# A change to a kernel

A Trainium2 kernel in raw Bass. Each change is traced through the code before it is run; then its result is given, and at the end why.

## The inputs

From the reference program:

~~~python
kernel_name = 'mk_xattn_seq_d4_seqx_r8_04a61a'
~~~

The reference program's inputs, by name, type and shape:

~~~text
x: float32 [16, 128, 256]
ctx_2048: float32 [16, 128, 256]
mask_Bx1x2048_bf1: bool [16, 1, 256]
mask_1x1xSxS2_fc1: float32 [1, 1, 128, 128]
mask_Bx1xSxS2_ff1: float32 [16, 1, 128, 128]
L0_xattn_ln1_scale: float32 [256]
L0_xattn_ln1_offset: float32 [256]
L0_xattn_wq1: float32 [256, 2048]
L0_xattn_bq1: float32 [2048]
L0_xattn_wk1: float32 [256, 2048]
L0_xattn_bk1: float32 [2048]
L0_xattn_wv1: float32 [256, 2048]
L0_xattn_bv1: float32 [2048]
L0_xattn_wo1: float32 [2048, 256]
L0_xattn_bo1: float32 [256]
L0_xattn_bias_k1: float32 [1, 1, 16, 128]
L0_xattn_bias_v1: float32 [1, 1, 16, 128]
L0_xattn_ln2_scale: float32 [256]
L0_xattn_ln2_offset: float32 [256]
L0_xattn_wq2: float32 [256, 2048]
L0_xattn_bq2: float32 [2048]
L0_xattn_wk2: float32 [256, 2048]
L0_xattn_bk2: float32 [2048]
L0_xattn_wv2: float32 [256, 2048]
L0_xattn_bv2: float32 [2048]
L0_xattn_wo2: float32 [2048, 256]
L0_xattn_bo2: float32 [256]
L0_xattn_bias_k2: float32 [1, 1, 16, 128]
L0_xattn_bias_v2: float32 [1, 1, 16, 128]
L0_xattn_ln_mlp_scale: float32 [256]
L0_xattn_ln_mlp_offset: float32 [256]
L0_xattn_w_fc1: float32 [256, 1024]
L0_xattn_b_fc1: float32 [1024]
L0_xattn_w_fc2: float32 [1024, 256]
L0_xattn_b_fc2: float32 [256]
L1_xattn_Wq: float32 [128, 128]
L1_xattn_bq: float32 [128]
L1_xattn_Wk: float32 [128, 128]
L1_xattn_bk: float32 [128]
L1_xattn_Wv: float32 [128, 128]
L1_xattn_bv: float32 [128]
L2_xattn_ln1_s: float32 [256]
L2_xattn_ln1_b: float32 [256]
L2_xattn_w_qkv: float32 [256, 768]
L2_xattn_b_qkv: float32 [768]
L2_xattn_w_ao: float32 [256, 256]
L2_xattn_b_ao: float32 [256]
L2_xattn_ln2_s: float32 [256]
L2_xattn_ln2_b: float32 [256]
L2_xattn_w_q: float32 [256, 256]
L2_xattn_b_q: float32 [256]
L2_xattn_w_kv: float32 [256, 512]
L2_xattn_b_kv: float32 [512]
L2_xattn_w_co: float32 [256, 256]
L2_xattn_b_co: float32 [256]
L2_xattn_ln3_s: float32 [256]
L2_xattn_ln3_b: float32 [256]
L2_xattn_w1: float32 [256, 1024]
L2_xattn_b1: float32 [1024]
L2_xattn_w2: float32 [1024, 256]
L2_xattn_b2: float32 [256]
L3_xattn_Wq: float32 [128, 128]
L3_xattn_Wk: float32 [128, 128]
L3_xattn_Wv: float32 [128, 128]
L3_xattn_Wo: float32 [128, 128]
L3_xattn_ln_q_g: float32 [128]
L3_xattn_ln_q_b: float32 [128]
L3_xattn_ln_kv_g: float32 [128]
L3_xattn_ln_kv_b: float32 [128]
L3_xattn_ffn_ln_g: float32 [128]
L3_xattn_ffn_ln_b: float32 [128]
L3_xattn_W1: float32 [128, 256]
L3_xattn_b1: float32 [256]
L3_xattn_W2: float32 [256, 128]
L3_xattn_b2: float32 [128]
~~~

## The kernel

This version passes the check below. Parts that the changes do not touch are left out, as marked.

~~~python
from contextlib import ExitStack
import numpy as np
import concourse.bass as bass
from concourse import mybir
from concourse.alu_op_type import AluOpType as ALU
F32 = mybir.dt.float32
F32R = mybir.dt.float32r
I32 = mybir.dt.int32
U8 = mybir.dt.uint8
ACT = mybir.ActivationFunctionType
X_AXIS = mybir.AxisListType.X
P = 128
B = 16
D = 256
DC = D // P
EPS = 1e-5
BANK = 512
H0 = 16
PAIRS = H0 // 2
GROUP = 4
GROUPS = B // GROUP
# ... lines 22 to 28 left out
ROUNDS = B // SLOTS
HN = 16
# ... lines 31 to 33 left out
PACK = 4
PACKS = HN // PACK
STEPS = HN // PACK
QUAD = P // PACK
UNITS = D // P
SHIFT = 3 * QUAD
HALF_HEADS = HN // 2
# ... lines 41 to 43 left out
        self.sums, self.mean_var, self.rstd, self.shifted, self.work = sums, mean_var, rstd, shifted, work
class FeedForward:
    def __init__(self, sem):
        self.chain = sem("ff_chain")
        self.rows_normed = sem("ff_rows_normed")
        self.turned = sem("ff_turned")
# ... lines 50 to 54 left out
class FeedForward3:
    def __init__(self, sem):
        self.chain = sem("ff3_chain")
        self.x_copied = sem("ff3_x_copied")
        self.turned = sem("ff3_turned")
        self.rows_normed = sem("ff3_rows_normed")
# ... lines 61 to 65 left out
class Masked:
    def __init__(self, sem, name):
# ... lines 68 to 72 left out
        self.rows_normed = sem(f"{name}_rows_normed")
        self.turned = sem(f"{name}_turned")
# ... lines 75 to 78 left out
        self.spread = sem(f"{name}_spread")
# ... lines 80 to 84 left out
        self.exp_ready = sem(f"{name}_exp_ready")
        self.probs_turned = sem(f"{name}_probs_turned")
        self.probs_copied = sem(f"{name}_probs_copied")
        self.sums = sem(f"{name}_sums")
        self.sums_copied = sem(f"{name}_sums_copied")
        self.sums_turned = sem(f"{name}_sums_turned")
# ... lines 91 to 95 left out
class Packed:
    def __init__(self, sem, name):
        self.prep_chain = [sem(f"{name}_prep_chain{k}") for k in range(2)]
# ... lines 99 to 107 left out
        self.q_low = sem(f"{name}_q_low")
        self.k_low = sem(f"{name}_k_low")
        self.spread = sem(f"{name}_spread")
# ... lines 111 to 114 left out
        self.max_turned = sem(f"{name}_max_turned")
        self.max_high = sem(f"{name}_max_high")
        self.max_low = sem(f"{name}_max_low")
        self.max_moved = sem(f"{name}_max_moved")
        self.shifted = sem(f"{name}_shifted")
        self.exp_ready = sem(f"{name}_exp_ready")
        self.sums = sem(f"{name}_sums")
        self.sums_copied = sem(f"{name}_sums_copied")
        self.sums_turned = sem(f"{name}_sums_turned")
        self.heads_taken = sem(f"{name}_heads_taken")
        self.result = sem(f"{name}_result")
        self.x_added = sem(f"{name}_x_added")
class Schedule:
    def __init__(self, turned, q, q_side, k, v):
# ... lines 129 to 134 stand in the diff
        self.engine, self.sem, self.base, self.steps = engine, sem, base, 0
    def mark(self, instruction):
        self.steps += 1
        instruction.then_inc(self.sem, 1)
    def join(self):
        self.engine.wait_ge(self.sem, self.base + self.steps)
    def link(self, instruction):
        self.mark(instruction)
        self.join()
NEWTON = 3 * 3
def inverse_root(dve, chain, out, var, shifted, work, guess=True, newton=range(NEWTON)):
    if guess:
        chain.link(dve.tensor_scalar(shifted, var, EPS, None, ALU.add))
        chain.link(dve.tensor_scalar(out.bitcast(I32), shifted.bitcast(I32), -0.5, 1597463007.0,
                                     ALU.mult, ALU.add))
    for k in newton:
        if k % 3 == 0:
            chain.link(dve.scalar_tensor_tensor(work, out, -0.5, out, ALU.mult, ALU.mult))
        elif k % 3 == 1:
            chain.link(dve.tensor_tensor(work, work, shifted, ALU.mult))
        else:
            chain.link(dve.scalar_tensor_tensor(out, work, 1.5, out, ALU.add, ALU.mult))
def row_statistics(dve, chain, rows, stats, idle):
# ... lines 158 to 161 left out
    dve.sem_inc(idle, 1)
# ... lines 163 to 197 left out
def after(engine, sem, count):
    if not isinstance(count, int) or count > 0:
        engine.wait_ge(sem, count)
# ... lines 201 to 203 left out
def program(nc, t, out, outer):
    def sem(name):
        return outer.enter_context(nc.semaphore(name))
    def sbuf(scope, name, shape, dtype=F32):
        return scope.enter_context(nc.sbuf_tensor(name, shape, dtype))
    bank = [outer.enter_context(nc.psum_tensor(f"bank{k}", [P, BANK], F32)) for k in range(8)]
    x = sbuf(outer, "x", [P, B, D])
    zero = sbuf(outer, "zero", [P, 1])
    ident = sbuf(outer, "ident", [P, P])
    norm_rows = sbuf(outer, "norm_rows", [P, SLOTS, D])
    stats = Statistics(
        sums=sbuf(outer, "stat_sums", [P, 4, 6]), mean_var=sbuf(outer, "mean_var", [P, 4, 2]),
        rstd=sbuf(outer, "rstd", [P, 4]), shifted=sbuf(outer, "stat_shifted", [P, 4]),
        work=sbuf(outer, "stat_work", [P, 4]))
# ... lines 218 to 253 left out
    with ExitStack() as scope1:
# ... lines 255 to 263 left out
        probs_t = [sbuf(scope1, f"probs_t{k}", [P, BANK]) for k in range(8)]
# ... lines 265 to 268 left out
        part_of_head = sbuf(scope1, "part_of_head", [P, PACK])
        wq_packed = sbuf(scope1, "wq_packed", [P, PACKS, PACK, QUAD])
        wk_packed = sbuf(scope1, "wk_packed", [P, PACKS, PACK, QUAD])
        q_packed = [sbuf(scope1, f"q_packed{u}", [P, PACKS, D], F32R) for u in range(SLOTS)]
        k_packed = [sbuf(scope1, f"k_packed{u}", [P, PACKS, D], F32R) for u in range(SLOTS)]
        keys_in = [sbuf(scope1, f"keys_in{u}", [P, D]) for u in range(SLOTS)]
        sums_copy = sbuf(scope1, "sums_copy", [P, PACKS, D])
# ... lines 276 to 305 left out
        with ExitStack() as scope_spread:
            q_spread = [sbuf(scope_spread, f"q_spread{u}", [P, HN, D], F32R) for u in range(SLOTS)]
# ... lines 308 to 325 left out
    idle = sem("idle")
# ... lines 327 to 336 left out
    rows_normed = sem("rows_normed")
# ... lines 338 to 351 left out
    exp_ready = sem("exp_ready")
# ... lines 353 to 361 left out
    later_loaded = sem("later_loaded")
    weights2_loaded = sem("weights2_loaded")
    attention2_loaded = sem("attention2_loaded")
    masks_ready = sem("masks_ready")
    masks_turned = sem("masks_turned")
    head_steps = sem("head_steps")
    setup_chain = sem("setup_chain")
    std_ready = sem("std_ready")
    out_stored = sem("out_stored")
    result_ready = sem("result_ready")
    ff = FeedForward(sem)
    ff3 = FeedForward3(sem)
    pk = Packed(sem, "pk")
# ... lines 375 to 380 stand in the diff
    pk.heads_copied = sem("pk_heads_copied")
    packed_ready = sem("packed_ready")
    score_bank = [bank[0], bank[1]]
    turn_bank = [bank[2], bank[3]]
    project_bank = [bank[0], bank[1]]
    wide_scores = [bank[2], bank[3]]
    wide_heads = [bank[4], bank[5]]
    wide_turned = bank[6]
    out_bank = bank[7]
    head_scores = [bank[0], bank[1], bank[2]]
    shifted_bank = [bank[3], bank[4]]
    sum_bank = bank[5][:, 0:D]
    spare = bank[5][:, D:2 * D]
# ... lines 394 to 444 left out
    def _(pe):
# ... lines 446 to 460 left out
        def turn_normed(layer, g):
            r = GROUPS * layer + g
            pe.wait_ge(rows_normed, GROUP * (r + 1))
# ... lines 464 to 476 left out
        def pairs(layer):
# ... lines 478 to 480 left out
            def project(gg, k, pair, piece):
                kind, half = piece // 2, piece % 2
                slot, n = k // GROUPS % 2, k % GROUPS
# ... lines 484 to 508 left out
            def window(g, k, pair, core, carry, following):
                gg = g + PAIRS * GROUPS * layer
                for b in range(GROUP):
                    ss = GROUP * gg + b
                    if core:
# ... lines 514 to 516 left out
                        if carry or layer or b >= 2:
                            pe.wait_ge(exp_ready, ss - 1)
# ... lines 519 to 544 left out
                    if b >= 2 and core or b < 2 and carry:
                        a = (b - 2) % GROUP
                        slot = (k if b >= 2 else k - 1) // GROUPS % 2
# ... lines 548 to 559 left out
        def feed_forward(which, weights_loaded):
            s = ff
            def turn(r):
                pe.wait_ge(s.rows_normed, SLOTS * (r + 1))
# ... lines 564 to 567 left out
                last.then_inc(s.turned, 1)
# ... lines 569 to 586 left out
            first = ROUNDS * which
# ... lines 588 to 593 left out
        def packed_window(third, prepare, finish, values, at):
            s = pk
            def window(b, u, core, carry, following, ahead, further, next_turn, ahead_turn):
                n = b + B * third
                def turn_maxima(m, half, source):
                    pe.wait_ge(s.max_ready, HN * m + HALF_HEADS * (half + 1))
# ... lines 600 to 609 left out
                def turn_sums(unit):
                    pe.wait_ge(s.sums_copied, PACKS * n)
                    if unit and third:
                        pe.wait_ge(s.heads_taken, UNITS * (n - 1) + 1)
                    elif following:
                        pe.wait_ge(s.k_low, 2 * (n + 1) + 1 + max(unit, third))
                    elif unit or third:
                        pe.wait_ge(s.x_added, n - 1)
                    elif core:
                        pe.wait_ge(s.v_ready, n + 1)
                    else:
                        pe.wait_ge(s.heads_taken, UNITS * (n - 1))
                    for g in range(PACKS):
                        last = pe.transpose(side[max(unit, third)][:, g * P:(g + 1) * P], sums_copy[:, g, unit * P:(unit + 1) * P],
                                            ident[:, :])
                    last.then_inc(s.sums_turned, 1)
                for j in range(HN):
                    if core:
                        if j % HALF_HEADS == 0:
                            pe.wait_ge(s.max_moved, 32 * (2 * n + j // HALF_HEADS + 1))
                        after(pe, s.exp_ready, HN * n + j - 1)
                        for c in range(UNITS):
                            last = pe.matmul(shifted_bank[j % 2][:, c * D:(c + 1) * D], k_packed[u][:, j // PACK, c * P:(c + 1) * P],
                                             q_spread[u][:, j, :], start=True, stop=True)
                        last.then_inc(s.shifted, 1)
# ... lines 635 to 642 stand in the diff
                                             q_spread[1 - u][:, j, unit * P:(unit + 1) * P], k_packed[1 - u][:, j // PACK, :],
                                             start=True, stop=True)
                        last.then_inc(s.scores, 1)
                    if j % PACK == 1 and (j > 1 and core or j == 1 and carry):
                        g = (j - 5) // PACK if j > 1 else PACKS - 1
                        v = vn[u] if j > 1 else vn[1 - u]
                        if g == 0:
                            pe.wait_ge(s.v_ready, n + 1)
                        pe.wait_ge(s.exp_ready, HN * n + j - 1)
                        after(pe, s.sums_copied, PACKS * n + j // PACK - 1)
                        if j == 5:
                            pe.wait_ge(s.max_low, 2 * n + 2)
                        if j == 9 and third and carry:
                            pe.wait_ge(s.heads_copied, n - B)
                        if j == 13 and following:
                            pe.wait_ge(s.max_low, 2 * (n + 1) + 1)
                        for c in range(UNITS):
                            for m in range(PACK):
                                last = pe.matmul(sum_bank[m * QUAD:(m + 1) * QUAD, :], v[:, c, PACK * g + m, :],
                                                 probs_t[(PACK * g + m) % 8][:, c * D:(c + 1) * D], start=c == 0, stop=c == UNITS - 1)
                        last.then_inc(s.sums, 1)
                    if core and j == MAXIMA_TURNED[1]:
                        if carry:
                            pe.wait_ge(s.sums_copied, PACKS * n)
# ... lines 667 to 673 left out
                    if following and j == MAXIMA_TURNED[0]:
                        if core:
                            pe.wait_ge(s.sums_copied, PACKS * n + 2)
                        turn_maxima(n + 1, 0, maxima[1 - u])
                    if ahead and j == at.q[0]:
# ... lines 679 to 682 left out
                        elif carry:
                            pe.wait_ge(s.heads_taken, UNITS * (n - 1) + 1)
# ... lines 685 to 695 left out
                    if following and j == at.v:
                        if ahead and not third:
                            pe.wait_ge(s.q_low, 2 * (n + 2) + 1)
                        elif carry:
                            pe.wait_ge(s.heads_taken, UNITS * n)
# ... lines 701 to 706 left out
                    if ahead and j == at.k[0]:
# ... lines 708 to 710 left out
                        elif not third:
                            pe.wait_ge(s.q_low, 2 * (n + 2) + 1)
                        project("k", 0, 0)
                    if ahead and j == at.k[1]:
                        pe.wait_ge(s.q_low, 2 * (n + 2) + (1 if third else 2))
                        project("k", 1, 1)
            over_steps(pe, window)
        def layer1():
# ... lines 719 to 727 left out
            def prepare(b, n, j, core, following, ahead):
                pass
            def finish(n, j, core, following):
                if j == 9:
                    pe.wait_ge(s.heads_taken, UNITS * n)
# ... lines 733 to 738 left out
        def layer2(cross):
            s = n2
            pe.wait_ge(attention2_loaded, loads2_count)
            def window(b, u, core, carry, following, ahead, further, next_turn, ahead_turn):
                n = b + B * cross
                for j in range(STEPS):
                    g = STEPS * n + j
                    turns = j >= 2 and core or j < 2 and carry
                    if core:
                        if j == 0:
                            pe.wait_ge(s.qk_ready, n + 1)
                        pe.wait_ge(s.spread, g + 1)
# ... lines 751 to 753 left out
                    if turns:
                        pe.wait_ge(s.exp_ready, g - 1)
# ... lines 756 to 814 left out
        def layer3():
            s = pk
            pe.wait_ge(packed_ready, 2)
            def prepare(b, n, j, core, following, ahead):
                if ahead and j == 1:
                    pe.wait_ge(s.placed, 2 * (b + 3))
                    if following:
                        pe.wait_ge(s.q_low, 2 * (n + 1) + 2)
                    for k in range(4):
                        last = pe.transpose(side[0][:, k * P:(k + 1) * P], placed_packed[:, k // 2, k % 2 * P:(k % 2 + 1) * P],
                                            ident[:, :])
                    last.then_inc(s.turned, 1)
                if ahead and j == 9:
                    pe.wait_ge(s.rows_normed, b + 3)
                    for k in range(4):
                        last = pe.transpose(side[0][:, k * P:(k + 1) * P], norm_packed[:, k // 2, k % 2 * P:(k % 2 + 1) * P],
                                            ident[:, :])
                    last.then_inc(s.turned_back, 1)
# ... lines 833 to 888 left out
    def _(act):
# ... lines 890 to 894 left out
        def split_normed(layer, g):
# ... lines 896 to 905 left out
            for c in range(DC):
                act.wait_ge(normed_ready, DC * r + c + 1)
                act.activation(normed_high[:, c, g * TOK:(g + 1) * TOK], normed[:, c, :], ACT.Copy).then_inc(normed_high_ready, 1)
# ... lines 909 to 915 left out
        def pairs(layer):
            def copy_keys(gg, k, h):
                slot, n = k // GROUPS % 2, k % GROUPS
# ... lines 919 to 922 left out
                act.activation(keys[:, h, :, 0:P], project_bank[h][:, :].rearrange("p (b k) -> p b k", b=GROUP), ACT.Identity,
                               bias=columns[slot][:, 1, h:h + 1]).then_inc(k_copied, 1)
            def window(g, k, pair, core, carry, following):
                gg = g + PAIRS * GROUPS * layer
                for b in range(GROUP):
# ... lines 928 to 934 left out
                    if core:
                        act.wait_ge(max_ready, ss + 1)
                        for h in range(2):
                            last = act.activation(probs0[:, b, h, :], wide_scores[b % 2][:, h * KEYS0:(h + 1) * KEYS0], ACT.Exp,
                                                  bias=neg_max0[:, b, h:h + 1], accum_out=sums0[:, b, h:h + 1])
                        last.then_inc(exp_ready, 1)
                    if turns:
                        slot = (k if b else k - 1) // GROUPS % 2
                        act.wait_ge(heads_ready, ss)
                        for h in range(2):
                            last = act.activation(heads_high[:, h, a, :], wide_heads[a % 2][:, h * P:(h + 1) * P], ACT.Identity,
                                                  bias=columns[slot][:, 3, h:h + 1])
# ... lines 947 to 950 left out
        def feed_forward(which, norm, function):
            s = ff
            def scale(r):
                act.wait_ge(s.turned, r + 1)
# ... lines 955 to 957 left out
            def gelus(r, more):
                for f in range(F0 // P):
                    act.wait_ge(s.up_ready, F0 // P // 2 * r + f // 2 + 1)
                    act.activation(hidden[:, f, :], bank[1 + f // 2][:, (f % 2) * D:(f % 2 + 1) * D], function,
                                   bias=b_up[:, which, f:f + 1]).then_inc(s.hidden_ready, 1)
                if more:
                    scale(r + 1)
            first = ROUNDS * which
            scale(first)
            with act.Fori(0, ROUNDS - 1) as i:
                gelus(first + i, True)
            gelus(first + ROUNDS - 1, False)
        def packed_window(third, prepare, finish, q_bias, k_bias, at):
            s = pk
            def high(name, m, half, slot):
                projected, target, bias, ready = ((s.q_projected, q_packed[slot], q_bias, s.q_high) if name == "q" else
                                                  (s.k_projected, k_packed[slot], k_bias, s.k_high))
                bank = at.q_side[half] if name == "q" else half
                act.wait_ge(projected, 2 * m + half + 1)
                if bias is None:
                    last = act.activation(target[0:SHIFT, 2 * half:2 * half + 2, :],
                                          side[bank][0:SHIFT, :].rearrange("p (g d) -> p g d", g=2), ACT.Copy)
                else:
                    for k in range(2):
                        g = 2 * half + k
                        last = act.activation(target[0:SHIFT, g, :], side[bank][0:SHIFT, k * D:(k + 1) * D], ACT.Identity,
                                              bias=bias[0:SHIFT, g:g + 1])
                last.then_inc(ready, 1)
            def window(b, u, core, carry, following, ahead, further, next_turn, ahead_turn):
                n = b + B * third
# ... lines 988 to 1004 stand in the diff
                        high("q", n + 2, 0, u)
                    if ahead and j == at.q[1] + 1:
                        high("q", n + 2, 1, u)
                    if ahead and j == at.k[0] + 1:
                        high("k", n + 2, 0, u)
            over_steps(act, window)
        def layer1():
            s = pk
            act.wait_ge(packed_ready, 1)
            def prepare(b, u, j):
                pass
            def finish(b, n, j):
                if j == 10:
                    act.wait_ge(s.result, n)
                    act.sem_inc(idle, 1)
                    act.activation(mean_t[:, ds(b - 1, 1), :].rearrange("p a d -> p (a d)"), side[1][:, 0:D], ACT.Copy)
                    act.activation(std_t[:, ds(b - 1, 1), :].rearrange("p a d -> p (a d)"), side[1][:, D:2 * D], ACT.Relu)\
                       .then_inc(s.x_added, 1)
            packed_window(0, prepare, finish, bq1, bias1[:, 1, :], SCHEDULE1)
            act.wait_ge(s.x_added, B)
            act.activation(std_t[:, :, :], std_t[:, :, :], ACT.Sqrt).then_inc(std_ready, 1)
        def layer2(cross):
            s = n2
            norm = 3 + cross
            def window(b, u, core, carry, following, ahead, further, next_turn, ahead_turn):
                n = b + B * cross
                for j in range(STEPS):
                    g = STEPS * n + j
                    turns = j >= 2 and core or j < 2 and carry
                    if following and j == 1:
                        act.wait_ge(s.projected, n + 2)
                        for c in range(DC):
                            act.activation(qn[1 - u][:, c * P:(c + 1) * P], aux[1][:, c * P:(c + 1) * P], ACT.Identity,
                                           bias=b_q2[:, cross, c:c + 1], scale=SCALE2)
# ... lines 1039 to 1042 left out
                    if turns:
                        act.wait_ge(s.probs_turned, g - 1)
                        after(act, s.sums, g - 3)
                        act.activation(probs_t[j % 2][:, :], turn_bank[0][:, :], ACT.Copy).then_inc(s.probs_copied, 1)
                    if carry and j == 3:
                        act.wait_ge(s.heads_turned, n)
                        act.activation(heads_t[0][:, :], aux[2][:, 0:D], ACT.Copy).then_inc(s.heads_copied, 1)
                    if j >= 1 and core or j == 0 and carry:
# ... lines 1051 to 1055 left out
                        last.then_inc(s.exp_ready, 1)
                    if turns:
                        act.wait_ge(s.sums, g - 1)
                        act.activation(sums_copy[:, (j - 2) % STEPS, 0:P], step_sums[j % 2][:, 0:P], ACT.Copy).then_inc(s.sums_copied, 1)
                    if ahead and j == 3:
                        act.wait_ge(s.turned, n + 3)
                        for c in range(DC):
                            last = act.activation(rows_t[u][:, c, :], aux[0][:, c * P:(c + 1) * P], ACT.Identity,
                                                  bias=norm_offset[:, norm, c:c + 1], scale=norm_scale[:, norm, c:c + 1])
# ... lines 1065 to 1068 left out
        def layer3():
            s = pk
            def prepare(b, u, j):
                if j == 10:
                    act.wait_ge(s.turned_back, b + 3)
                    act.sem_inc(idle, 1)
                    act.activation(x[:, ds(b + 2, 1), :].rearrange("p a d -> p (a d)"), side[0][:, 0:D], ACT.Identity,
                                   bias=ln3[:, 1:2], scale=ln3[:, 0:1])
                    act.activation(keys_in[u][:, :], side[0][:, D:2 * D], ACT.Identity,
                                   bias=ln3[:, 3:4], scale=ln3[:, 2:3]).then_inc(s.in_ready, 1)
            def finish(b, n, j):
                if j == 8:
                    act.wait_ge(s.heads_turned, b)
                    act.activation(heads_t[0][:, :], spare[:, :], ACT.Copy).then_inc(s.heads_copied, 1)
            packed_window(1, prepare, finish, None, None, SCHEDULE3)
        def feed_forward3():
            s = ff3
            def copy(i):
                after(act, s.turned, i)
                act.sem_inc(idle, 1)
                act.activation(rows3[:, :, :], x[:, ds(SLOTS * i, SLOTS), :], ACT.Copy).then_inc(s.x_copied, 1)
            def hidden_layer(i, more):
# ... lines 1091 to 1093 left out
                act.activation(hidden3_in[:, :], bank[1][:, :], ACT.Identity, bias=ln3[:, 5:6], scale=ln3[:, 4:5]).then_inc(s.in_ready, 1)
                for f in range(2):
                    act.wait_ge(s.up_ready, 2 * i + f + 1)
                    act.activation(hidden3[:, f, :], bank[2 + f][:, :], ACT.Gelu, bias=b3_up[:, f:f + 1]).then_inc(s.hidden_ready, 1)
            act.wait_ge(pk.x_added, 2 * B)
# ... lines 1099 to 1113 left out
    def _(dve):
# ... lines 1115 to 1122 left out
        def norm_two(chain, i, sem_ready):
# ... lines 1124 to 1126 left out
            dve.sem_inc(idle, 1)
# ... lines 1128 to 1136 left out
        NORM_TWO = 2 * SLOTS + 11
# ... lines 1138 to 1158 left out
        def norm_and_split(layer):
# ... lines 1160 to 1170 left out
            dve.wait_ge(rows_normed, B * (layer + 1))
            Chain(dve, split_chain, NORM_GROUP * GROUPS * (layer + 1) + layer).link(
                dve.tensor_tensor(x[:, :, :], x[:, :, :], row_bias[:, layer:layer + 1, :].broadcast_to([P, B, D]), ALU.add))
        def pairs(layer):
            def copy_queries(gg, k, h):
                slot = k // GROUPS % 2
# ... lines 1177 to 1179 left out
            def copy_values(gg, k, half):
                slot = k // GROUPS % 2
                dve.wait_ge(v_ready, 2 * gg + half + 1)
                dve.tensor_tensor(v0[k % 2][:, 2 * half:2 * half + 2, :], project_bank[half][:, :].rearrange("p (b d) -> p b d", b=2),
                                  value_bias[slot][:, :, :].broadcast_to([P, 2, D]), ALU.add).then_inc(v_copied, 1)
            def window(g, k, pair, core, carry, following):
                gg = g + PAIRS * GROUPS * layer
                for b in range(GROUP):
                    ss = GROUP * gg + b
                    if core:
# ... lines 1190 to 1193 left out
                        dve.wait_ge(exp_ready, ss + 1)
# ... lines 1195 to 1203 left out
                    if b > 0 and core or b == 0 and carry:
                        a, slot = (b - 1) % GROUP, (k if b else k - 1) // GROUPS % 2
# ... lines 1206 to 1211 left out
                    if b == 3 and core or b == 1 and carry:
                        done = 2 * gg + b // 2
                        n, half = (k if b == 3 else k - 1) % GROUPS, 1 - b // 2
                        rows = x[:, GROUP * n + 2 * half:GROUP * n + 2 * half + 2, :]
                        dve.wait_ge(out_ready, done)
                        dve.wait_ge(x_added, done - 8 + ADD_CREDIT)
                        dve.tensor_tensor(rows, rows, out_bank[:, :].rearrange("p (b d) -> p b d", b=2), ALU.add).then_inc(x_added, 1)
# ... lines 1219 to 1224 left out
        def feed_forward(which, bias):
            s = ff
            steps = NORM_TWO + 1
            first = ROUNDS * which
            def norm(i):
# ... lines 1230 to 1232 left out
                dve.sem_inc(idle, 1)
                norm_two(chain, i, s.rows_normed)
                dve.wait_ge(s.rows_normed, SLOTS * (r + 1))
                add_row_bias(chain, i, bias)
                chain.join()
            def add(i):
                dve.wait_ge(s.down_ready, first + i + 1)
# ... lines 1240 to 1247 left out
            dve.wait_ge(s.x_added, first + ROUNDS)
# ... lines 1249 to 1256 left out
        def packed_window(third, prepare, finish, values, q_bias, k_bias, at):
            s = pk
            def low(name, m, half, slot):
                high, target, bias, quad, ready = ((s.q_high, q_packed[slot], q_bias, 2, s.q_low) if name == "q" else
# ... lines 1261 to 1263 left out
                packs = slice(2 * half, 2 * half + 2)
# ... lines 1265 to 1273 left out
            def split_maxima(m, half, early):
                k = 2 * m + half + 1
                turned = spare[0:HALF_HEADS * UNITS, half * P:(half + 1) * P]
                if early:
                    dve.wait_ge(s.max_turned, k)
                    dve.tensor_copy(max_high[half][:, :], turned).then_inc(s.max_high, 1)
                else:
                    dve.wait_ge(s.max_high, k)
                    dve.tensor_tensor(max_low[half][:, :], turned, max_high[half][:, :].bitcast(F32), ALU.subtract).then_inc(s.max_low, 1)
            def window(b, u, core, carry, following, ahead, further, next_turn, ahead_turn):
                n = b + B * third
                for j in range(HN):
                    def split(early):
                        if core and j == MAXIMA_TURNED[1] + 1:
                            split_maxima(n, 1, early)
                        if following and j == MAXIMA_TURNED[0] + 1:
                            split_maxima(n + 1, 0, early)
                    split(True)
                    if following and j == 1:
                        low("k", n + 1, 1, 1 - u)
                    if carry:
# ... lines 1295 to 1306 stand in the diff
                        finish(b, n, j, False)
                    if ahead:
                        prepare(b + 2, n + 2, u, j, ahead_turn, following, False)
                    if ahead and j == at.q[0] + 2:
                        low("q", n + 2, 0, u)
                    if ahead and j == at.q[1] + 2:
                        low("q", n + 2, 1, u)
                    if following and j == at.q[1] + 2 - HN:
                        low("q", n + 1, 1, 1 - u)
                    if ahead and j == at.k[0] + 2:
                        low("k", n + 2, 0, u)
            over_steps(dve, window)
        def layer1():
            s = pk
# ... lines 1321 to 1344 left out
            dve.sem_inc(packed_ready, 1)
            KEYS, VALUES, HEADS = 4, 5, 8
            def keys_of(b, n, u, j, turn, following, early):
# ... lines 1348 to 1369 left out
                else:
                    chain.steps = 4
                    chain.join()
                    dve.tensor_scalar(keys_in[u][:, :], scratch1[:, :], key_mean[:, 0:1], None, ALU.add).then_inc(s.in_ready, 1)
            def values_of(b, n, u, step):
                chain = Chain(dve, s.values_chain, VALUES * n)
                v = scratch_values[:, :].rearrange("p (c d) -> p c d", c=2)
                if step == 1:
# ... lines 1378 to 1380 left out
                    dve.tensor_tensor(v, side[0][:, 0:D].rearrange("p (c d) -> p c d", c=2),
                                      bv1[:, :, :].broadcast_to([P, 2, P]), ALU.add).then_inc(s.v_taken, 1)
                if step in (2, 3):
# ... lines 1384 to 1386 left out
                    heads = v[:, c, :].rearrange("p (h e) -> p h e", h=HN)
# ... lines 1388 to 1395 left out
            def moments(b, n, j, early):
# ... lines 1397 to 1400 left out
                sums = side[unit][:, :].rearrange("p (h e) -> p h e", h=HN)
                mean, square = heads_out[unit][:, 0:P], heads_out[unit][:, P:2 * P]
                chain.steps = 4 * unit + (0, 1, 2, 4)[2 * (j % 2) + (not early)]
                if j % 2 == 0 and early:
                    dve.wait_ge(s.sums_turned, UNITS * (n - 1) + unit + 1)
# ... lines 1406 to 1419 left out
            n, mean, var, rstd, shifted, work = (row_sums[:, k, :] for k in range(6))
# ... lines 1421 to 1439 left out
        def layer2(cross):
# ... lines 1441 to 1447 left out
            def norm_row(n, b, u, j):
                chain = Chain(dve, s.norm_chain, NORM * n)
                row = x[:, ds(b, 1), :].rearrange("p a d -> p (a d)")
                if j == 0:
                    chain.mark(dve.bn_stats(stats.sums[:, 0, :], row))
                    chain.join()
                    dve.sem_inc(idle, 1)
# ... lines 1455 to 1459 left out
                elif j == 2:
                    chain.steps = 13
                    dve.tensor_scalar(norm_rows[:, u, :], row, stats.mean_var[:, 0, 0:1], stats.rstd[:, 0:1], ALU.subtract, ALU.mult)\
                       .then_inc(s.rows_normed, 1)
                    dve.wait_ge(s.rows_normed, n + 1)
                    chain.link(dve.tensor_tensor(row, row, row_bias[:, 3 + cross, :], ALU.add))
            def window(b, u, core, carry, following, ahead, further, next_turn, ahead_turn):
                n = b + B * cross
                mask = cross_mask[u] if cross else self_mask
                for j in range(STEPS):
# ... lines 1470 to 1475 left out
                    if core:
                        wide = [P, PACK, P]
                        after(dve, s.exp_ready, g - 1)
                        dve.wait_ge(s.scores, g + 1)
                        dve.tensor_tensor(scores_masked[j % 2][:, :].rearrange("p (h k) -> p h k", h=PACK),
                                          score_bank[j % 2][:, :].rearrange("p (h k) -> p h k", h=PACK),
                                          mask[:, 0:1, :].broadcast_to(wide), ALU.mult).then_inc(s.masked, 1)
                    if ahead:
                        norm_row(n + 2, b + 2, u, j)
                    if following and j == 2:
                        dve.wait_ge(s.values, n + 2)
                        after(dve, s.sums, STEPS * n)
                        dve.tensor_tensor(vn[1 - u][:, 0, :, 0:16], aux[0][:, 0:D].rearrange("p (h e) -> p h e", h=HN),
                                          b_v2[:, cross, :].rearrange("p (h e) -> p h e", h=HN), ALU.add).then_inc(s.v_ready, 1)
                    if carry and j == 2:
                        dve.wait_ge(s.sums_turned, n)
                        sums = aux[2][:, :].rearrange("p (h e) -> p h e", h=HN)
                        Chain(dve, s.heads_chain, n - 1).link(dve.reciprocal(inverse[:, 0, :].unsqueeze(2), sums[:, :, 16:17]))
                        weighted(0, heads_out[0][:, :], sums[:, :, 0:16]).then_inc(s.heads_taken, 1)
# ... lines 1495 to 1499 left out
                    if carry and j == 3:
                        dve.wait_ge(s.result, n)
                        row = x[:, ds(b - 1, 1), :].rearrange("p a d -> p (a d)")
                        dve.tensor_tensor(row, row, aux[2][:, D:2 * D], ALU.add).then_inc(s.x_added, 1)
            over_steps(dve, window)
            dve.wait_ge(s.x_added, B * (1 + cross))
        def norm_columns(chain, tiles, outs, sem_ready):
            row_statistics(dve, chain, tiles, stats, idle)
            for k, (tile, target) in enumerate(zip(tiles, outs)):
                ins = dve.tensor_scalar(target, tile, stats.mean_var[:, k, 0:1], stats.rstd[:, k:k + 1], ALU.subtract, ALU.mult)
                if k < len(tiles) - 1:
                    chain.mark(ins)
            ins.then_inc(sem_ready, 1)
            chain.join()
        def layer3():
            s = pk
            chain = setup
            pack_weights(chain, w3[:, 0, :], w3[:, 1, :])
            for u in range(SLOTS):
                chain.mark(dve.memset(vn[u][:, :, :, :], 0.0))
            chain.join()
            for u in range(SLOTS):
# ... lines 1522 to 1563 stand in the diff
                        if k < 3:
                            chain.mark(ins)
                        else:
                            ins.then_inc(s.rows_normed, 1)
            def values_of(b, n, u, step):
                if step > 1:
                    return
                dve.wait_ge(s.v_projected, n + 1)
                dve.tensor_copy(vn[u][:, :, :, 0:8], side[1][:, 0:D].rearrange("p (c h e) -> p c h e", c=2, h=HN)).then_inc(s.v_ready, 1)
            def heads_of(b, n, j, early):
                if j in (4, 6):
                    unit = (j - 4) // 2
                    chain = Chain(dve, s.heads_chain[1], HEADS * (b - 1))
                    sums = side[1][:, :].rearrange("p (h e) -> p h e", h=HN)
                    if early:
                        chain.steps = unit
                        dve.wait_ge(s.sums_turned, UNITS * (n - 1) + unit + 1)
                        chain.mark(dve.reciprocal(inverse[:, unit, :].unsqueeze(2), sums[:, :, 8:9]))
                    else:
                        chain.steps = unit + 1
                        chain.join()
                        weighted(unit, heads_out[unit][:, 0:P], sums[:, :, 0:8]).then_inc(s.heads_taken, 1)
                elif j == 10 and not early:
                    dve.wait_ge(s.result, n)
                    row = x[:, ds(b - 1, 1), :].rearrange("p a d -> p (a d)")
                    dve.tensor_tensor(row, row, side[1][:, 0:D], ALU.add).then_inc(s.x_added, 1)
            packed_window(1, inputs_of, heads_of, values_of, None, None, SCHEDULE3)
            dve.wait_ge(s.x_added, 2 * B)
        def feed_forward3():
            s = ff3
            steps = statistics_steps(4) + 3
            def norm(i):
                chain = Chain(dve, s.chain, steps * i)
                dve.wait_ge(s.turned, i + 1)
                after(dve, s.turned_back, i)
                dve.sem_inc(idle, 1)
                norm_columns(chain, [bank[0][:, k * P:(k + 1) * P] for k in range(4)],
                             [norm3[:, k // 2, k % 2 * P:(k % 2 + 1) * P] for k in range(4)], s.rows_normed)
                dve.wait_ge(s.rows_normed, i + 1)
                assert chain.steps == steps, (chain.steps, steps)
            def add(i):
                dve.wait_ge(s.down_ready, i + 1)
                dve.wait_ge(out_stored, 16 * (i + 1))
                dve.scalar_tensor_tensor(result[:, :, :], bank[4][:, :].rearrange("p (u d) -> p u d", u=SLOTS), b3_down[:, 0:1],
                                         x[:, ds(SLOTS * i, SLOTS), :], ALU.add, ALU.add).then_inc(result_ready, 1)
# ... lines 1609 to 1614 left out
        dve.sem_inc(x_added, ADD_CREDIT)
        dve.sem_inc(heads_split, GROUP)
# ... lines 1617 to 1627 left out
    def _(pool):
# ... lines 1629 to 1631 left out
        chain = Chain(pool, ident_ready)
        chain.link(pool.memset(zero[:, :], 0.0))
        chain.link(pool.memset(ident[:, :], 0.0))
        chain.link(pool.affine_select(out=ident[:, :], in_=ident[:, :], compare_op=ALU.not_equal, fill=1.0, base=0,
                                      pattern=[[-1, P]], channel_multiplier=1))
        pool.sem_inc(weights_split, 1)
        steps = 9
        for layer in range(2):
            with pool.Fori(0, PAIRS // 2) as i:
                for slot in range(2):
# ... lines 1642 to 1651 left out
                    chain.join()
                    pool.tensor_tensor(value_bias[slot][:, 0, :], pair_rows[:, 0, :], pair_rows[:, 1, :], ALU.subtract)\
                        .then_inc(weights_split, 1)
        pool.wait_ge(x_added, 8 * 2 * PAIRS + ADD_CREDIT)
        for size, target in ((8, head_of_8), (16, head_of_16)):
            n = P // size
            chain = Chain(pool, head_steps, 3 * (size // 16))
            chain.link(pool.memset(target[:, :], 1.0))
            chain.link(pool.affine_select(out=target[:, :], in_=target[:, :], compare_op=ALU.is_ge, fill=0.0, base=0,
                                          pattern=[[-size, n]], channel_multiplier=1))
            chain.link(pool.affine_select(out=target[:, :], in_=target[:, :], compare_op=ALU.is_ge, fill=0.0, base=size - 1,
                                          pattern=[[size, n]], channel_multiplier=-1))
        def spread_queries(third):
            s = pk
            def place(m, slot, turn):
                pool.wait_ge(s.loaded[slot], 16 * (ROUNDS + turn + 1))
                pool.sem_inc(idle, 1)
                pool.tensor_tensor(placed_packed[:, 0, :], x[:, ds(m, 1), :].rearrange("p a d -> p (a d)"),
                                   positions[:, :], ALU.add).then_inc(s.placed, 1)
# ... lines 1671 to 1691 stand in the diff
            def window(b, u, core, carry, following, ahead, further, next_turn, ahead_turn):
                n = b + B * cross
                mask = cross_mask[u] if cross else self_mask
                wide = [P, PACK, P]
                def spread(m):
                    c, first = m // 2, PACK * m % 8
                    pool.tensor_tensor(km[1 - u][:, m * BANK:(m + 1) * BANK].rearrange("p (h k) -> p h k", h=PACK),
                                       kn[1 - u][:, c * P:(c + 1) * P].unsqueeze(1).broadcast_to(wide),
                                       head_of_16[:, first:first + PACK].unsqueeze(2).broadcast_to(wide), ALU.mult)\
                        .then_inc(s.spread, 1)
                for j in range(STEPS):
                    if core:
                        pool.wait_ge(s.masked, STEPS * n + j + 1)
                        scores = scores_masked[j % 2][:, :].rearrange("p (h k) -> p h k", h=PACK)
                        pool.tensor_tensor(scores, scores, mask[:, 1:2, :].broadcast_to(wide), ALU.add).then_inc(s.mask_added, 1)
                    if following and j == 1:
                        pool.wait_ge(s.qk_ready, n + 2)
                        spread(0)
                    elif following and j == 2:
# ... lines 1711 to 1721 left out
    def _(sp):
# ... lines 1723 to 1742 left out
        sp.sem_inc(out_stored, 16)
# ... lines 1744 to 1798 left out
        def load_masked():
# ... lines 1800 to 1805 left out
            with sp.Fori(1, ROUNDS) as i:
                for u in range(SLOTS):
                    last = B + SLOTS * (i - 1) + u + 1
                    sp.wait_ge(n2.turned, last)
# ... lines 1810 to 1850 left out
~~~

## The check

Each version is built for the chip and then run in the instruction-level simulator with its race detector on. The run must end, and the outputs must be finite and agree with the reference within bounds. A version can fail by a data race, a semaphore race, a deadlock, NaN or inf, wrong values, a read of memory that it has not written, or a refusal by the build. The simulator fills memory that was never written with NaN and refuses most reads of bytes that still belong to an earlier tile.

## Change 1, to the kernel above

~~~diff
--- before.py
+++ after.py
@@ -129,6 +129,9 @@
         self.turned, self.q, self.q_side, self.k, self.v = turned, q, q_side, k, v
 SCHEDULE1 = Schedule(turned=(3, 3), q=(6, 11), q_side=(0, 1), k=(12, 15), v=9)
 SCHEDULE3 = Schedule(turned=(3, 5), q=(12, 14), q_side=(1, 0), k=(11, 15), v=7)
+PREP3 = 4 + 4 + 3
+RSTD_STEPS = 2 + 3 * 4
+SPREAD = 2
 MAXIMA_TURNED = (11, 3)
 class Chain:
     def __init__(self, engine, sem, base=0):
@@ -375,6 +378,7 @@
     n2 = Masked(sem, "n2")
     pk.placed = sem("pk_placed")
     pk.turned = sem("pk_turned")
+    pk.rstd_ready = sem("pk_rstd_ready")
     pk.rows_normed = sem("pk_rows_normed")
     pk.turned_back = sem("pk_turned_back")
     pk.heads_turned = sem("pk_heads_turned")
@@ -635,8 +639,8 @@
                     if following:
                         if j % HALF_HEADS == 0:
                             pe.wait_ge(s.k_low, 2 * (n + 1) + j // HALF_HEADS + 1)
-                        if j % PACK == 0:
-                            pe.wait_ge(s.spread, PACKS * (n + 1) + j // PACK + 1)
+                        if j % SPREAD == 0:
+                            pe.wait_ge(s.spread, HN // SPREAD * (n + 1) + j // SPREAD + 1)
                         after(pe, s.max_ready, HN * (n + 1) + j + 1 - scores_between(1 - u, j))
                         for unit in range(UNITS):
                             last = pe.matmul(head_scores[packed_scores(1 - u, j)][:, unit * D:(unit + 1) * D],
@@ -988,17 +992,17 @@
                 for j in range(HN):
                     if following and j == 0:
                         high("k", n + 1, 1, 1 - u)
-                    if core:
-                        act.wait_ge(s.shifted, HN * n + j + 1)
-                        if j % PACK == 0:
-                            after(act, s.sums, PACKS * n + j // PACK - 1)
-                        act.activation(probs_t[j % 8][:, :], shifted_bank[j % 2][:, :], ACT.Exp, bias=zero[:, 0:1]).then_inc(s.exp_ready, 1)
                     if j % PACK == 2 and (j > 2 and core or j == 2 and carry):
                         g = (j - 6) // PACK if j > 2 else PACKS - 1
                         act.wait_ge(s.sums, PACKS * n + j // PACK)
                         act.activation(sums_copy[:, g, :], sum_bank[:, :], ACT.Copy).then_inc(s.sums_copied, 1)
                     if ahead:
                         prepare(b, u, j)
+                    if core:
+                        act.wait_ge(s.shifted, HN * n + j + 1)
+                        if j % PACK == 0:
+                            after(act, s.sums, PACKS * n + j // PACK - 1)
+                        act.activation(probs_t[j % 8][:, :], shifted_bank[j % 2][:, :], ACT.Exp, bias=zero[:, 0:1]).then_inc(s.exp_ready, 1)
                     if carry:
                         finish(b, n, j)
                     if ahead and j == at.q[0] + 1:
@@ -1295,12 +1299,12 @@
                         finish(b, n, j, True)
                     if ahead:
                         prepare(b + 2, n + 2, u, j, ahead_turn, following, True)
+                    split(False)
                     if following:
                         dve.wait_ge(s.scores, HN * (n + 1) + j + 1)
                         dve.tensor_reduce(maxima[1 - u][:, j, :],
                                           head_scores[packed_scores(1 - u, j)][:, :].rearrange("p (a k) -> p a k", a=UNITS),
                                           X_AXIS, ALU.max, negate=True).then_inc(s.max_ready, 1)
-                    split(False)
                     if following and j > at.v:
                         values(b + 1, n + 1, 1 - u, j - at.v)
                     if carry:
@@ -1522,42 +1526,28 @@
                 chain.mark(dve.memset(vn[u][:, :, :, 8], 1.0))
             chain.join()
             dve.sem_inc(packed_ready, 1)
-            PREP, HEADS = 4 + 4 + 11 + 3, 2
+            PREP, HEADS = PREP3, 2
             tiles = [side[0][:, k * P:(k + 1) * P] for k in range(4)]
             targets = [norm_packed[:, k // 2, k % 2 * P:(k % 2 + 1) * P] for k in range(4)]
             def inputs_of(b, n, u, j, turn, following, early):
                 chain = Chain(dve, s.prep_chain[1], PREP * b)
-                def root(done, guess, newton):
-                    chain.steps = done
-                    chain.join()
-                    inverse_root(dve, chain, stats.rstd[:, :], stats.mean_var[:, :, 1], stats.shifted[:, :], stats.work[:, :],
-                                 guess, newton)
-                if j in (2, 3) and not early:
-                    if j == 2:
-                        if following:
-                            dve.wait_ge(s.prep_chain[1], PREP * b)
-                            dve.wait_ge(s.rows_normed, b)
-                        dve.wait_ge(s.turned, b + 1)
-                    for k in (2 * (j - 2), 2 * (j - 2) + 1):
+                if j == 2 and not early:
+                    if following:
+                        dve.wait_ge(s.prep_chain[1], PREP * b)
+                        dve.wait_ge(s.rows_normed, b)
+                    dve.wait_ge(s.turned, b + 1)
+                    for k in range(4):
                         chain.mark(dve.bn_stats(stats.sums[:, k, :], tiles[k]))
-                elif j == 4 and early:
+                elif j == 3 and early:
                     chain.steps = 4
                     chain.join()
                     dve.sem_inc(idle, 1)
                     for k in range(4):
                         chain.mark(dve.bn_aggr(stats.mean_var[:, k, :], stats.sums[:, k, :]))
-                elif j == 4:
-                    root(8, True, range(0))
-                elif j == 5 and early:
-                    root(10, False, range(0, 2))
-                elif j == 5:
-                    root(12, False, range(2, 4))
-                elif j == 6 and early:
-                    root(14, False, range(4, 6))
-                elif j == 6:
-                    root(16, False, range(6, NEWTON))
                 elif j in (7, 8) and not early:
-                    chain.steps = 19 + 2 * (j - 7)
+                    if j == 7:
+                        dve.wait_ge(s.rstd_ready, RSTD_STEPS * (b + 1))
+                    chain.steps = 8 + 2 * (j - 7)
                     for k in (2 * (j - 7), 2 * (j - 7) + 1):
                         ins = dve.tensor_scalar(targets[k], tiles[k], stats.mean_var[:, k, 0:1], stats.rstd[:, k:k + 1],
                                                 ALU.subtract, ALU.mult)
@@ -1671,21 +1661,52 @@
                 pool.tensor_tensor(placed_packed[:, 1, :], cn[slot][:, :], positions[:, :], ALU.add).then_inc(s.placed, 1)
             if third:
                 place(0, 0, 0)
+            def inverse_roots(m):
+                chain = Chain(pool, s.rstd_ready, RSTD_STEPS * m)
+                rstd, shifted, work = stats.rstd[:, :], stats.shifted[:, :], stats.work[:, :]
+                def step(instruction):
+                    chain.link(instruction)
+                    pool.sem_inc(idle, 1)
+                pool.wait_ge(s.prep_chain[1], PREP3 * m + 8)
+                pool.sem_inc(idle, 1)
+                step(pool.tensor_scalar(shifted, stats.mean_var[:, :, 1], EPS, None, ALU.add))
+                step(pool.tensor_scalar(rstd.bitcast(I32), shifted.bitcast(I32), -0.5, 1597463007.0, ALU.mult, ALU.add))
+                for _ in range(3):
+                    step(pool.tensor_tensor(work, rstd, rstd, ALU.mult))
+                    step(pool.tensor_tensor(work, work, shifted, ALU.mult))
+                    step(pool.tensor_scalar(work, work, -0.5, 1.5, ALU.mult, ALU.add))
+                    step(pool.tensor_tensor(rstd, rstd, work, ALU.mult))
             def window(b, u, core, carry, following, ahead, further, next_turn, ahead_turn):
                 n = b + B * third
-                if further and third:
-                    pool.wait_ge(s.turned, b + 3)
-                    place(b + 3, 1 - u, ahead_turn + u)
-                if ahead:
-                    for g in range(PACKS):
-                        if g % 2 == 0:
-                            pool.wait_ge(s.q_low, 2 * (n + 2) + g // 2 + 1)
+                def spread(m, slot, pack):
+                    pool.wait_ge(s.q_low, 2 * m + pack // 2 + 1)
+                    for first in range(PACK * pack, PACK * (pack + 1), SPREAD):
+                        heads = slice(first - PACK * pack, first - PACK * pack + SPREAD)
+                        wide = [P, SPREAD, D]
+                        pool.tensor_tensor(q_spread[slot][:, first:first + SPREAD, :],
+                                           q_packed[slot][:, pack:pack + 1, :].bitcast(F32).broadcast_to(wide),
+                                           part_of_head[:, heads].unsqueeze(2).broadcast_to(wide), ALU.mult).then_inc(s.spread, 1)
+                def spread_ahead(packs):
+                    for pack in packs:
                         if core:
-                            pool.wait_ge(s.shifted, HN * n + PACK * (g + 1))
-                        wide = [P, PACK, D]
-                        pool.tensor_tensor(q_spread[u][:, PACK * g:PACK * (g + 1), :],
-                                           q_packed[u][:, g:g + 1, :].bitcast(F32).broadcast_to(wide),
-                                           part_of_head[:, :].unsqueeze(2).broadcast_to(wide), ALU.mult).then_inc(s.spread, 1)
+                            pool.wait_ge(s.shifted, HN * n + PACK * (pack + 1))
+                        spread(n + 2, u, pack)
+                if third:
+                    if following:
+                        if carry:
+                            pool.wait_ge(s.shifted, HN * n)
+                        spread(n + 1, 1 - u, 2)
+                    if ahead:
+                        inverse_roots(b + 2)
+                    if following:
+                        spread(n + 1, 1 - u, 3)
+                    if further:
+                        pool.wait_ge(s.turned, b + 3)
+                        place(b + 3, 1 - u, ahead_turn + u)
+                    if ahead:
+                        spread_ahead((0, 1))
+                elif ahead:
+                    spread_ahead(range(PACKS))
             over_steps(pool, window)
         def layer2(cross):
             s = n2
~~~

### Trace

1. The diff, hunk by hunk.
 - Constants: `PREP3` = 11, `RSTD_STEPS` = 14, `SPREAD` = 2.
 - New semaphore `pk.rstd_ready`.
 - PE: the `s.spread` wait goes from one count per 4 heads to one per 2 heads.
 - ACT window: the Exp block, with its wait on `s.shifted`, moves below the `sums_copy` copy and `prepare`.
 - DVE window: `split(False)` moves above the max reduction.
 - DVE `inputs_of`: four `bn_stats` at j=2, `bn_aggr` at j=3; the Newton steps go, and j=7 waits on `rstd_ready`.
 - Pool: `inverse_roots` on `stats.rstd/shifted/work`; spreading in 2-head pieces, packs 2 and 3 of unit n+1 now at the top of the next window in layer 3.

2. Spread counts. Each unit makes 4 packs × 2 pieces = 8 increments, and PE waits for `8*(n+1) + j//2 + 1`. Layer 1 leaves 16×8 = 128, which is the base for n+1 = 16. In layer 3 the Pool order is unit 16 packs 0 and 1 (window b=-2, to 132), then packs 2 and 3 (window b=-1, to 136), then unit 17 packs 0 and 1. Scores at j=8 of unit 16 need 133, the first piece of pack 2. The order is right.

3. Does the late spread overwrite `q_spread` too soon? In a middle window, packs 2 and 3 of n+1 go to slot 1-u, last used by unit n-1. `pool.wait_ge(s.shifted, HN * n)` covers every shifted matmul of units up to n-1. Packs 0 and 1 of n+2 wait for `HN * n + PACK * (pack + 1)`, which covers heads 0..3 and 0..7 of unit n in that slot. Closed.

4. Root handover. Pool waits for `PREP3*m + 8`: 4 stats and 4 aggregates after the 11m earlier marks. DVE's increments come from one queue, and with `following` it waits for 11m and `rows_normed` m before the next stats. Every Pool step is linked on `rstd_ready`, 2 + 3×4 = 14, and DVE waits for 14(m+1). `mean_var` of unit m is read by Pool in the first of those 14 steps, before DVE can write unit m+1. `rstd` is next written after DVE's `prep_chain` and `rows_normed` waits. The Trainium skill's GPSIMD page says consecutive Pool instructions are no barrier between cores; the join in `link` supplies one. All operands are SBUF, so the PSUM ban is respected. The recurrence r(1.5 − 0.5·r²·v) is the same Newton step. Closed.

5. Can Pool and DVE wait on each other? In window b, pack 2 needs `q_low` half 1 of n+1, which DVE makes at j=0 (14+2−16). `inverse_roots(b+2)` needs DVE j=3, which needs PE's `turned` at j=1, which needs `placed` from Pool's preceding window. DVE j=7 needs only that root result. Scores at j=7 need pack 1, spread in the previous window. At b=-2, `place(0, 0, 0)` gives placed = 2, exactly PE's first wait. No cycle.

6. `split(False)`: at DVE j=4 and j=12 it waits only for DVE's own `max_high`, and reads `spare` before PE's waits on `max_low` at j=5 and j=13. Moving it up releases PE earlier. Closed.

7. ACT reorder, deadlock question. At j=2, 6, 10, 14 the copy now waits before Exp(j). PE's sums at j−1 wait for `exp_ready >= HN*n + j - 2` by that j's own formula; at PE j=5 that is 16n+4, given by ACT j=0..3. `max_low` 2n+2 comes from DVE j=4, fed by the transposed maxima at PE j=3, which wait for `sums_copied` 4n from ACT j=2. At j=10 `prepare` waits for `turned_back`, from PE j=9 and DVE j=8, neither of which needs Exp(10). No cycle shown.

8. ACT reorder, buffer question. The old Exp(6) began with `act.wait_ge(s.shifted, HN * n + j + 1)`, that is 16n+7. As the queue is FIFO, this put the j=6 copy behind PE's j=6 shifted matmul, hence behind everything PE did in j=5. Now the copy at j=6 waits only for `s.sums >= PACKS*n + 1`, then writes `sums_copy[:, 0, :]`, g = (6−6)//4 = 0. Who still reads those bytes?

9. The reader is `turn_sums(unit)`, which transposes `sums_copy[:, g, unit*P:(unit+1)*P]` for g=0..3, the sums of unit n−1. Its call lines are left out. The PE window is printed without gap from the top of the j loop through the sums matmul and on to the wait in the `MAXIMA_TURNED[1]` block; every gap inside the loop lies after the sums matmul. So in any step, `turn_sums` comes after that step's sums. `SCHEDULE3` has `turned=(3, 5)`: unit 1 is turned at j=5. Other printed lines agree: `turn_sums(1)` with `third` waits for `heads_taken >= UNITS*(n-1)+1`, made by DVE at j=4, and DVE consumes the result at j=6.

10. With numbers, layer 3, b=1, n=17. PE j=5 issues sums, making `s.sums` = 69. ACT, past Exp(5) whose `shifted` is 278, reaches j=6, sees 69, and writes `sums_copy[:, 0, 0:256]`. PE then waits for `heads_taken` 33 and transposes `sums_copy[:, 0, 128:256]`. No wait on ACT's path covers those transposes: 278 comes from a matmul before them, 279 is now awaited only after the copy. PE's `sums_copied >= 68` orders the earlier copies, not this one. A write and a read of the same SBUF bytes are left unordered, in every carried core window.

11. Layer 1 has `turned=(3, 3)`: both turns precede the j=5 sums, so its j=6 copy stays ordered. The j=10 and j=14 copies in layer 3 wait for sums issued after j=5, so they are ordered too. The fault is the j=6 copy alone.

12. Weighed: spread counts, root handover and wait cycles close. The moved Exp took away the `shifted` wait that kept pack 0's copy behind `turn_sums(1)`. The forecast is a data race on `sums_copy`, from layer 3's first window that is both core and carry; wrong values could follow but the race is met first. The residual doubt is the unseen call line.

Verdict before the run: it fails with a data race (chance of passing: 10 in 100).

### Result

The version failed with a data race.

~~~text
RaceCondition: Single-core race (core 0)
WRITE(sums_copy) without proper synchronization with prior op READ(sums_copy) which is PE instruction #10790, but this WRITE is only synchronized with PE instructions through #10789.
Prior Instruction I-8330 :  PE Matmult wait:S[pk_heads_taken]>=R[PE_tmp_8327] out=[dt.float32@bank7_set:[[512, 128], [1, 128]]] in=[dt.float32@ident_set:[[128, 128], [1, 128]], dt.float32@sums_copy_set+128:[[1024, 128], [1, 128]]] start_tensor_calc=True stop_tensor_calc=True is_transpose=True tile_size=(128, 128) tile_position=(0, 0) 
Current Instruction I-12363 : ACT Activation wait:S[pk_sums]>=R[Activation_tmp_12360] out=[dt.float32@sums_copy_set:[[1024, 128], [1, 256]]] in=[dt.float32@bank5_set:[[512, 128], [1, 256]], 0, 1, 0] func=ActivationFunctionType.Copy  update:S[pk_sums_copied]++1
~~~

## Trying a fix

Step 10 found this fault. The WRITE, I-12363, is its copy into pack 0 on `pk_sums`; the READ, I-8330 (PE #10790), is unit 1's first transpose, from `sums_copy+128` behind `pk_heads_taken`. ACT needs `sums_turned` at `UNITS * n` before that copy.

~~~diff
--- before.py
+++ after.py
@@ -996,4 +996,6 @@
                         g = (j - 6) // PACK if j > 2 else PACKS - 1
                         act.wait_ge(s.sums, PACKS * n + j // PACK)
+                        if carry and j == 6:
+                            act.wait_ge(s.sums_turned, UNITS * n)
                         act.activation(sums_copy[:, g, :], sum_bank[:, :], ACT.Copy).then_inc(s.sums_copied, 1)
                     if ahead:
~~~

Two turns per carried window bring `sums_turned` to `UNITS * n`, so both units are read before pack 0 is overwritten. The next increment waits for `sums_copied` from a later copy, so it follows this wait. PE's turn at j=5 needs DVE's j=4 and nothing from Exp(6), so no cycle appears. The remaining risk is a second race in the moved root or spread work, hidden until now; the printed counts there close. Chance of passing: 84 in 100.

The patched version passed the check.

The run confirms that no fault is reported once ACT waits for both turns; the patched version was not run on a chip. The patch cures the race and keeps the whole change. It gives up the overlap of the j=6 copy with `turn_sums(1)`. In layer 1 the wait adds no needed order, by step 11. Keeping the Exp above the copy at j=6 alone should restore the old order too, but that was not run. The passing run tests no hunk of the change alone.

## Why change 1 failed

The rule, from the message and the code, is that a write must be ordered after another engine's earlier read of the same bytes, by a wait directly before it or by one further up its queue. Before the change, `act.wait_ge(s.shifted, HN * n + j + 1)` stood ahead of the copy and supplied that reach as a side effect of ACT's queue order.

On a chip the transpose could read overwritten sums: the Trainium skill's architecture page calls unsynced concurrent access to the same memory a real hazard.

The trace in hindsight. Step 8 decided it, by naming the `shifted` wait that the moved Exp took away; steps 9 and 10 found the reader, and their counts for n=17 recompute.

Step 9 rested on the left-out call line of `turn_sums`, placed by elimination and by `SCHEDULE3`. The message settles that the transposes come after the last PE instruction that the copy is ordered behind. It does not print n, so the first window of step 10 remains likely.

The patched version keeps the rest of the change and passes, which agrees with steps 2 to 7 in the simulator without testing each hunk alone.

To carry over. When an instruction with its wait is moved below another on the same queue, check which reads and writes by other engines that wait had ordered before the instruction now issued first, especially for a reused buffer such as `sums_copy`.
